# A change to a kernel

A Trainium2 kernel in Tile. Each change is traced through the code before it is run; then its result is given, and at the end why.

## The inputs

From the reference program:

~~~python
kernel_name = 'mk_perceiver_d4_seqx_r4_a4ad10'
~~~

The reference program's inputs, by name, type and shape:

~~~text
x: float32 [2, 256, 256]
ctx_1024: float32 [2, 4096, 256]
L0_xattn_edge_index: int32 [2, 16]
L0_xattn_Wq: float32 [256, 256]
L0_xattn_bq: float32 [256]
L0_xattn_Wk: float32 [256, 256]
L0_xattn_bk: float32 [256]
L0_xattn_Wv: float32 [256, 256]
L0_xattn_bv: float32 [256]
L0_attn_Wq: float32 [256, 256]
L0_attn_bq: float32 [256]
L0_attn_Wk: float32 [256, 256]
L0_attn_bk: float32 [256]
L0_attn_Wv: float32 [256, 256]
L0_attn_bv: float32 [256]
L0_attn_Wo: float32 [256, 256]
L0_attn_bo: float32 [256]
L0_ffn_w_gate: float32 [1024, 256]
L0_ffn_w_up: float32 [1024, 256]
L0_ffn_w_down: float32 [256, 1024]
L1_xattn_Wq: float32 [16, 256, 64]
L1_xattn_bq: float32 [16, 64]
L1_xattn_Wk: float32 [16, 256, 64]
L1_xattn_bk: float32 [16, 64]
L1_xattn_Wv: float32 [16, 256, 64]
L1_xattn_bv: float32 [16, 64]
L1_xattn_Wo: float32 [1024, 256]
L1_xattn_bo: float32 [256]
L1_attn_W_in: float32 [256, 1344]
L1_attn_conv_w: float32 [128, 1, 4]
L1_attn_conv_b: float32 [128]
L1_attn_W_dt: float32 [64, 512]
L1_attn_dt_bias: float32 [512]
L1_attn_A_log: float32 [512, 16]
L1_attn_D: float32 [512]
L1_attn_W_out: float32 [512, 256]
L1_ffn_weight_int8: int8 [256, 256]
L1_ffn_weight_scale: float32 [256, 1]
L1_ffn_bias: float32 [256]
L2_xattn_pe: float32 [512, 64]
L2_xattn_W_in: float32 [256, 256]
L2_xattn_b_in: float32 [256]
L2_xattn_g_ln: float32 [256]
L2_xattn_beta_ln: float32 [256]
L2_xattn_Wp1: float32 [64, 320]
L2_xattn_bp1: float32 [320]
L2_xattn_Wp2: float32 [320, 256]
L2_xattn_bp2: float32 [256]
L2_xattn_a: float32 [1]
L2_xattn_g1: float32 [256]
L2_xattn_be1: float32 [256]
L2_xattn_W1a: float32 [256, 512]
L2_xattn_b1a: float32 [512]
L2_xattn_W1b: float32 [512, 256]
L2_xattn_b1b: float32 [256]
L2_xattn_g2: float32 [256]
L2_xattn_be2: float32 [256]
L2_xattn_W2a: float32 [256, 512]
L2_xattn_b2a: float32 [512]
L2_xattn_W2b: float32 [512, 256]
L2_xattn_b2b: float32 [256]
L2_attn_Wq: float32 [256, 256]
L2_attn_Wk: float32 [256, 256]
L2_attn_Wv: float32 [256, 256]
L2_ffn_norm1_w: float32 [256]
L2_ffn_norm2_w: float32 [256]
L2_ffn_wq: float32 [256, 256]
L2_ffn_wk: float32 [256, 256]
L2_ffn_wv: float32 [256, 256]
L2_ffn_wo: float32 [256, 256]
L2_ffn_router_w: float32 [256, 8]
L2_ffn_sh_gate: float32 [256, 512]
L2_ffn_sh_up: float32 [256, 512]
L2_ffn_sh_down: float32 [512, 256]
L2_ffn_e_gate: float32 [8, 256, 512]
L2_ffn_e_up: float32 [8, 256, 512]
L2_ffn_e_down: float32 [8, 512, 256]
L3_xattn_w_q: float32 [256, 256]
L3_xattn_w_kv: float32 [256, 32]
L3_xattn_w_concat: float32 [256, 256]
L3_attn_gamma: float32 [256]
L3_attn_beta: float32 [256]
L3_attn_Wq: float32 [256, 256]
L3_attn_Wk: float32 [256, 256]
L3_attn_Wv: float32 [256, 256]
L3_attn_Wr: float32 [256, 256]
L3_attn_u_bias: float32 [16, 16]
L3_attn_v_bias: float32 [16, 16]
L3_attn_Wo: float32 [256, 256]
L3_attn_bo: float32 [256]
L3_attn_rel_pos_emb: float32 [2501, 256]
L3_ffn_gate_w: float32 [8, 256]
L3_ffn_gate_b: float32 [8]
L3_ffn_w1: float32 [8, 1024, 256]
L3_ffn_b1: float32 [8, 1024]
L3_ffn_w2: float32 [8, 256, 1024]
L3_ffn_b2: float32 [8, 256]
~~~

## The kernel

This version passes the check below. Parts that the changes do not touch are left out, as marked.

~~~python
from contextlib import ExitStack, contextmanager
from functools import partial
import numpy as np
import concourse.bass as bass
import concourse.tile as tile
from concourse import bass_isa, mybir
from concourse.bass import ds, ts
from concourse.masks import make_identity
F32 = mybir.dt.float32
BF16 = mybir.dt.bfloat16
I8 = mybir.dt.int8
U32 = mybir.dt.uint32
AF = mybir.ActivationFunctionType
ALU = mybir.AluOpType
AX = mybir.AxisListType
PSUM = bass.MemoryType.PSUM
DRAM = bass.MemoryType.DRAM
P = 128
B = 2
L = 256
D = 256
NT = B * L // P
NK = 4096
H = 16
# ... lines 25 to 39 left out
def _rope_tables():
    inv = (1.0 / 10000.0 ** (np.arange(0, 16, 2, dtype=np.float32) / np.float32(16))).astype(np.float32)
    ang = (np.arange(L, dtype=np.float32)[:, None] * inv[None, :]).astype(np.float32)
    both = np.stack([np.cos(ang), np.sin(ang)], 1).astype(np.float32)
    return np.ascontiguousarray(both.reshape(2, P, 2, 8).transpose(1, 0, 2, 3))
def _dft_tables():
# ... lines 46 to 57 left out
    for shift in (0, 1):
# ... lines 59 to 62 left out
        fh.append(_kp(np.concatenate([re, im, re_n]).T.astype(np.float32)))
# ... lines 64 to 81 left out
def _layout(a):
# ... lines 83 to 178 left out
    def packed(parts, axis):
        at, n = {}, 0
        for name, v in parts.items():
            at[name] = (n, v.shape[axis])
            n += v.shape[axis]
        return np.ascontiguousarray(np.concatenate(list(parts.values()), axis)), at
# ... lines 185 to 187 left out
class Perceiver:
# ... lines 189 to 195 left out
        self.wp = pool(name="wp", bufs=4)
        self.sm = pool(name="sm", bufs=4)
# ... lines 198 to 202 left out
        self.ps = ctx.enter_context(self.tc.tile_pool(name=f"ps_{name}", bufs=1, space=PSUM))
        self.n_banks = {"mm": mm, "tr": tr, "acc": acc}
    def col(self, name, i=0):
        at, n = self.col_at[name]
# ... lines 207 to 209 left out
        at, n = self.col_at[name]
        return self.cols[:, at : at + n]
    def row(self, pool, name):
        at, n = self.row_at[name]
# ... lines 214 to 216 left out
    def weight(self, name, i=None):
        src = self.dram[name] if i is None else self.dram[name][i]
# ... lines 219 to 222 left out
        return self.ps.tile(shape, F32, name=f"ps_{tag}", tag=tag, bufs=self.n_banks[tag])
    def acc(self, shape):
        return self.ps.tile(shape, F32, name="acc", tag="acc", bufs=self.n_banks["acc"])
    def evac(self, out, in_):
        self.n_evac += 1
        if self.n_evac % 2:
            self.nc.scalar.copy(out, in_)
        else:
            self.nc.vector.tensor_copy(out, in_)
# ... lines 232 to 234 left out
    def in_order(self, *engines):
        block = self.nc.cur_bb.bb
        start = len(block.instructions)
        yield
        assert self.nc.cur_bb.bb is block
        last = {}
        for i in block.instructions[start:]:
            if i.engine in engines:
                if i.engine in last:
                    self.tc.add_manual_dep(
                        i, last[i.engine].name,
                        mybir.DependencyInfo(mybir.DependencyClass.NoSync, mybir.DependencyReason.DATA),
                        reason="in_order",
                    )
                last[i.engine] = i
# ... lines 250 to 253 left out
    def in_turn(units):
        waiting = None
        for front, back in units:
            got = front()
            if waiting is not None:
                waiting[0](waiting[1])
            waiting = back, got
        waiting[0](waiting[1])
# ... lines 262 to 282 left out
    def rmsnorm(self, x, eps=1e-6):
# ... lines 284 to 286 left out
        for t in range(NT):
            nc.scalar.activation(xn[:, t, :], x[:, t, :], AF.Square, accum_out=ss[:, t : t + 1])
# ... lines 289 to 293 left out
    def to_T(self, x, pool=None, name="xT", gain=None, shift=None, dtype=F32):
# ... lines 295 to 297 left out
        for c in range(c_n):
# ... lines 299 to 301 left out
            if shift is not None:
                nc.vector.tensor_scalar(xT[:, c, :], ps, self.col(gain, c), self.col(shift, c), ALU.mult, ALU.add)
            elif gain is not None:
                nc.vector.tensor_scalar_mul(xT[:, c, :], ps, self.col(gain, c))
            else:
                self.evac(xT[:, c, :], ps)
        return xT
    def linear(self, xT, w, add, out=None):
        y = out if out is not None else self.xp.tile([P, NT, D], F32, name="xres", tag="xres")
        for t in range(NT):
            ps = self.bank([P, D])
            self.mm(ps, [(xT[:, c, ts(t, P)], w[:, c, :]) for c in range(w.shape[1])])
            self.nc.vector.tensor_add(y[:, t, :], ps, add[:, t, :])
# ... lines 315 to 320 left out
    def ctx_chunks(self, pool, b, bufs=None):
        out = []
        for c in range(4):
            t = pool.tile([P, KC, 1024], F32, name="ctxT", tag="ctxT", bufs=bufs)
            self.nc.sync.dma_start(t, self.dram["ctxT"][:, b * 4 + c])
            out.append(t)
        return out
    def ctx_softmax(self, pool, score, scale, shift=None):
        nc = self.nc
        mx = self.sm.tile([P, 8], F32, name="mx", tag="mx")
        halves = []
        for h in range(2):
            s = pool.tile([P, HK], F32, name="S", tag="S")
            for i in range(4):
# ... lines 335 to 337 left out
                first, op = (scale, ALU.mult) if shift is None else (shift, ALU.add)
                nc.vector.tensor_scalar(
                    s[:, ts(i, 512)], ps, first, None, op, ALU.max, accum_out=mx[:, j : j + 1]
                )
            halves.append(s)
        nm = self.sm.tile([P, 1], F32, name="nm", tag="nm")
        nc.vector.tensor_reduce(nm, mx, AX.X, ALU.max, negate=True)
        k = 1.0
        if shift is not None:
            nc.vector.tensor_scalar_mul(nm, nm, scale)
            k = scale
        sums = self.sm.tile([P, 2], F32, name="sums", tag="sums")
        for h in range(2):
            nc.scalar.activation(halves[h], halves[h], AF.Exp, bias=nm, scale=k, accum_out=sums[:, h : h + 1])
        rec = self.sm.tile([P, 1], F32, name="rec", tag="rec")
        nc.vector.tensor_add(rec, sums[:, 0:1], sums[:, 1:2])
        nc.vector.reciprocal(rec, rec)
        return halves, rec
    def weigh(self, pool, halves, steps):
        nc = self.nc
        prev = None
        for g in range(8):
            ps = self.bank([P, 512], "tr")
            for i in range(4):
                k = 4 * g + i
                nc.tensor.transpose(ps[:, ts(i, P)], halves[k // 16][:, ts(k % 16, P)], self.ident)
            pt = pool.tile([P, 512], F32, name="PT", tag="PT")
            self.evac(pt, ps)
            if prev is not None:
                for i in range(4):
                    steps(4 * (g - 1) + i, prev[:, ts(i, P)])
            prev = pt
        for i in range(4):
            steps(28 + i, prev[:, ts(i, P)])
    def l0_xattn(self, x, cpool):
        nc = self.nc
        with ExitStack() as s:
            pool = s.enter_context(self.tc.tile_pool(name="l0x", bufs=1))
            pt_pool = s.enter_context(self.tc.tile_pool(name="l0x_pt", bufs=4))
            sp = s.enter_context(self.tc.tile_pool(name="l0x_s", bufs=4))
# ... lines 378 to 387 left out
            for c in range(KC):
                ps = self.bank([P, NT * P])
                self.mm(ps, [(wk[:, k, ts(c, P)], qT[:, k, :]) for k in range(KC)])
                self.evac(qkT[:, c, :], ps)
# ... lines 392 to 398 left out
            def unit(t, ctx):
# ... lines 400 to 410 left out
                def back(got):
                    halves, rec = got
                    if t % 2 == 0:
                        ctx["rows"] = []
                        for c in range(4):
                            ct = np_.tile([P, 8, D], F32, name="ctx", tag="ctx")
                            nc.sync.dma_start(ct, self.dram["ctx"][:, ds(t // 2 * 32 + c * 8, 8)])
                            ctx["rows"].append(ct)
                    av = self.acc([P, D])
                    self.weigh(
                        pt_pool,
                        halves,
                        lambda k, blk: nc.tensor.matmul(
                            av, blk, ctx["rows"][k // 8][:, k % 8, :], start=k == 0, stop=k == 31
                        ),
                    )
                    nc.vector.tensor_scalar_mul(u[:, t, :], av, rec)
# ... lines 428 to 435 left out
    def proj_heads(self, pool, name, w, xT, biases=(None,)):
        outs = [pool.tile([P, 4, NT * P], F32, name=f"{name}{i}") for i in range(len(biases))]
        for c in range(4):
            ps = self.bank([P, NT * P])
            self.mm(ps, [(w[:, k, ts(c, P)], xT[:, k, :]) for k in range(KC)])
            for o, bias in zip(outs, biases):
                if bias is None:
                    self.evac(o[:, c, :], ps)
                else:
                    one = self.col_at[bias][1] == 1
                    self.nc.vector.tensor_scalar_add(o[:, c, :], ps, self.col(bias, 0 if one else c))
        return outs
    def proj_tokens(self, pool, w, xT, bias=None):
        n = w.shape[2]
        y = pool.tile([P, NT, n], F32, name=f"tok{n}")
        for t in range(NT):
            ps = self.bank([P, n])
            self.mm(ps, [(xT[:, k, ts(t, P)], w[:, k, :]) for k in range(KC)])
            if bias is None:
                self.evac(y[:, t, :], ps)
            else:
                self.nc.vector.tensor_add(y[:, t, :], ps, bias)
        return y
    def proj_values(self, pool, w, xT, bias=None):
# ... lines 460 to 463 left out
        for t in range(NT):
# ... lines 465 to 467 left out
            if bias is None:
                self.evac(v[:, t, :, 0:16], split(ps))
            else:
                nc.vector.tensor_add(v[:, t, :, 0:16], split(ps), split(bias))
        return v
    def rope_heads(self, pool, qk, interleaved):
# ... lines 474 to 478 left out
        with self.tc.tile_pool(name="rope", bufs=4) as rp, self.tc.tile_pool(name="rope2", bufs=2) as rp2:
            padded = []
            for t in range(NT):
# ... lines 482 to 503 left out
                padded.append(pad.rearrange("p (s h) d -> p s (h d)", s=2))
            for s, dst in enumerate((qT, kT)):
                for c in range(4):
# ... lines 507 to 509 left out
                    self.evac(dst[:, c, :], ps)
        return qT, kT
    def heads_back(self, z, zT):
        nc = self.nc
        ps = self.bank([P, 4, P])
        for c in range(4):
            nc.tensor.transpose(ps[:, c, :], zT[:, c, :], self.ident)
        heads = ps.rearrange("p c (r w) -> p (c r) w", w=32)
        rec = self.sm.tile([P, H], F32, name="rech", tag="rech")
        nc.vector.reciprocal(rec, heads[:, :, 16])
        nc.vector.tensor_mul(
            z.rearrange("p (h d) -> p h d", d=16), heads[:, :, 0:16], rec.unsqueeze(2).to_broadcast([P, H, 16])
        )
    @staticmethod
    def steps_in_turn(*its):
        its = list(its)
        while its:
            for it in list(its):
                if next(it, it) is it:
                    its.remove(it)
    def self_attention(self, pool, qT, kT, v, scale):
        nc = self.nc
        z = pool.tile([P, NT, D], F32, name="z")
        with self.tc.tile_pool(name="sa_p", bufs=2) as sp, self.tc.tile_pool(name="sa_pt", bufs=10) as pp:
            def maxima(t):
# ... lines 535 to 538 left out
                for j in range(2):
                    for r in range(4):
# ... lines 541 to 547 left out
                        nc.vector.tensor_reduce(lead[:, ts(j, 2), r], ps, AX.X, ALU.max, negate=True)
# ... lines 549 to 554 left out
            def weighing(b):
                avs = []
                todo = []
                def flush():
                    for c, r, pt in todo:
                        if c % 2 == 0 and r == 0:
                            avs.append(self.acc([P, 2, L]))
# ... lines 562 to 566 left out
                    todo.clear()
                for c in range(4):
                    pts = []
                    for pair in ((0, 1), (2, 3)):
                        tiles = [self.bank([P, 2, L], "tr") for _ in pair]
# ... lines 572 to 578 left out
                        for r, ps in zip(pair, tiles):
                            pt = pp.tile([P, 2, L], F32, name="PT", tag="PT")
                            nc.scalar.activation(pt, ps, AF.Exp, scale=scale)
                            pts.append((c, r, pt))
                        yield
                    flush()
                    todo.extend(pts)
                flush()
                zT = sp.tile([P, 4, L], F32, name="zTs", tag="zTs", bufs=1)
                for i in range(2):
                    self.evac(zT[:, ts(i, 2), :], avs[i])
                for qt in range(2):
                    self.heads_back(z[:, 2 * b + qt, :], zT[:, :, ts(qt, P)])
                yield
            def both(b):
                yield from maxima(2 * b)
                yield from maxima(2 * b + 1)
            self.steps_in_turn(both(0))
            self.steps_in_turn(both(1), weighing(0))
            self.steps_in_turn(weighing(1))
        return z
    def l0_attn(self, x):
        with self.tc.tile_pool(name="l0a", bufs=1) as pool:
            wqk, wv, wo = self.weight("l0a_wqk"), self.weight("l0a_wv"), self.weight("l0a_wo")
            bias = self.row(pool, "l0a_b")
            xnT = self.to_T(self.layernorm(x))
            qk = self.proj_tokens(pool, wqk, xnT, bias[:, 0:512])
            v = self.proj_values(pool, wv, xnT, bias[:, 512:768])
            qT, kT = self.rope_heads(pool, qk, interleaved=False)
            z = self.self_attention(pool, qT, kT, v, 0.25)
            zT = self.to_T(z, pool, "zT")
            return self.linear(zT, wo, self.plus_row(pool, x, bias[:, 768:1024]))
    def ternary(self, pool, name):
# ... lines 612 to 616 left out
        nc.vector.tensor_reduce(part, flat, AX.X, ALU.add, apply_absolute_value=True)
        total = self.sm.tile([P, 1], F32, name="total", tag="total")
        nc.gpsimd.partition_all_reduce(total, part, P, bass_isa.ReduceOp.add)
# ... lines 620 to 623 left out
        nc.vector.tensor_scalar(flat, flat, inv, ROUND, ALU.mult, ALU.add)
# ... lines 625 to 628 left out
    def act_quant(self, x):
        nc = self.nc
        step = self.sm.tile([P, NT], F32, name="step", tag="step")
        nc.vector.tensor_reduce(step, x, AX.X, ALU.max, apply_absolute_value=True)
        nc.vector.tensor_scalar_max(step, step, 1e-5)
        inv = self.sm.tile([P, NT], F32, name="sinv", tag="sinv")
        nc.vector.reciprocal(inv, step)
        nc.vector.tensor_scalar_mul(inv, inv, 127.0)
        nc.vector.tensor_scalar_mul(step, step, 1.0 / 127.0)
        for t in range(NT):
            nc.vector.tensor_scalar(x[:, t, :], x[:, t, :], inv[:, t : t + 1], ROUND, ALU.mult, ALU.add)
            nc.vector.tensor_scalar(x[:, t, :], x[:, t, :], ROUND, -128.0, ALU.subtract, ALU.max)
            nc.vector.tensor_scalar_min(x[:, t, :], x[:, t, :], 127.0)
        return step
    def l0_ffn(self, x):
        nc = self.nc
        with self.tc.tile_pool(name="l0f", bufs=1) as pool, self.tc.tile_pool(name="l0f2", bufs=3) as p2:
# ... lines 646 to 656 left out
            for t in range(NT):
                for j in range(2):
# ... lines 659 to 661 left out
                    g = p2.tile([P, 512], F32, name="gate")
# ... lines 663 to 667 left out
            hT = self.to_T(h, pool, "hqT", dtype=BF16)
            sd = self.sm.tile([P, NT], F32, name="sd", tag="sd")
            nc.vector.tensor_scalar_mul(sd, sh, md)
            y = self.xp.tile([P, NT, D], F32, name="xres", tag="xres")
            for t in range(NT):
                ps = self.bank([P, D])
                self.mm(ps, [(hT[:, k, ts(t, P)], wd[:, k, :]) for k in range(8)])
                nc.vector.scalar_tensor_tensor(y[:, t, :], ps, sd[:, t : t + 1], x[:, t, :], ALU.mult, ALU.add)
            return y
    def l1_xattn(self, x, cpool):
        nc = self.nc
        with ExitStack() as s:
            pool = s.enter_context(self.tc.tile_pool(name="l1x", bufs=1))
            p2 = s.enter_context(self.tc.tile_pool(name="l1x2", bufs=2))
            pt_pool = s.enter_context(self.tc.tile_pool(name="l1x_pt", bufs=10))
            sp = s.enter_context(self.tc.tile_pool(name="l1x_s", bufs=16))
            xnT = self.to_T(self.layernorm(x))
            wq, wk, wv, wo = (self.weight(f"l1x_w{n}") for n in "qkvo")
            rows = self.row(pool, "l1x_b")
            y = self.xp.tile([P, NT, D], F32, name="xres", tag="xres")
            for t in range(NT):
                nc.gpsimd.tensor_add(y[:, t, :], x[:, t, :], rows[:, 1024:1280])
            class Unit:
                def __init__(self, b, c, pr, batch, half):
                    self.b, self.c, self.pr, self.batch, self.half = b, c, pr, batch, half
                    self.s = {}
            def begin(u):
                B_ = u.batch
                if u.c == 0 and u.pr == 0:
                    B_["q"] = []
                    B_["nm"] = p2.tile([P, 2, 2, H], F32, name="nm2", tag="nm2")
                    B_["sum"] = p2.tile([P, 2, 2, H], F32, name="sum2", tag="sum2")
                if u.c == 0:
                    ps = self.bank([P, L], "tr")
                    self.mm(ps, [(wq[:, k, ts(u.pr, P)], xnT[:, k, ts(u.b, L)]) for k in range(KC)])
                    q = pool.tile([P, L], F32, name="qT", tag="qT", bufs=8)
                    nc.vector.tensor_scalar_add(q, ps, self.col("l1x_bq", u.pr))
                    B_["q"].append(q)
                if u.pr == 0:
                    u.half["ctx"] = []
                    for i in range(2):
                        t = cpool.tile([P, KC, 1024], F32, name="ctxT", tag="ctxT", bufs=3)
                        nc.sync.dma_start(t, self.dram["ctxT"][:, u.b * 4 + u.c * 2 + i])
                        u.half["ctx"].append(t)
                u.k = p2.tile([P, HK], F32, name="kT", tag="kT")
            def keys(u, i):
                if i == 0:
                    begin(u)
                ps = self.bank([P, 512], "tr")
                self.mm(
                    ps, [(wk[:, k, ts(u.pr, P)], u.half["ctx"][i // 2][:, k, ts(i % 2, 512)]) for k in range(KC)]
                )
                nc.scalar.activation(u.k[:, ts(i, 512)], ps, AF.Identity, bias=self.col("l1x_bk", u.pr))
            def values(u, g, vector):
                if g == 0:
                    u.v = p2.tile([P, 16, P], F32, name="v", tag="v")
                ps = self.bank([P, 4, P], "tr")
                for i in range(4):
                    kt = 4 * g + i
                    self.mm(
                        ps[:, i, :],
                        [(u.half["ctx"][kt // 8][:, k, ts(kt % 8, P)], wv[:, k, ts(u.pr, P)]) for k in range(KC)],
                    )
                self.copy(vector, u.v[:, ts(g, 4), :], ps)
            def scores(u, qt, step):
                if step == 0:
                    u.mx = p2.tile([P, 2, 4], F32, name="mx2", tag="mx2")
                for j in (2 * step, 2 * step + 1):
                    got = []
                    for hh in range(2):
                        part = slice(64 * hh, 64 * hh + 64)
                        ps = self.bank([P, 512])
                        nc.tensor.matmul(
                            ps, u.batch["q"][u.pr][part, ts(qt, P)], u.k[part, ts(j, 512)], start=True, stop=True
                        )
                        got.append(ps)
                    for hh in range(2):
                        u.s[qt, hh, j] = sp.tile([P, 512], F32, name="S", tag="S")
                        nc.vector.tensor_scalar(
                            u.s[qt, hh, j], got[hh], 1.0, None, ALU.mult, ALU.max,
# ... lines 748 to 764 stand in the diff
                    for hh in range(2):
                        ps = self.bank([P, 4, P], "tr")
                        for i in range(4):
                            nc.tensor.transpose(ps[:, i, :], u.s[qt, hh, j][:, ts(i, P)], self.ident)
                        pt = pt_pool.tile([P, 4, P], F32, name="PT", tag="PT")
                        self.copy(step, pt, ps)
                        pts.append((j, hh, pt))
                return u, qt, step, pts
            def weigh(u, qt, step, pts):
                if step == 0:
                    u.av = self.acc([P, P])
                for n in range(0, 4, 2):
                    for i in range(4):
                        for j, hh, pt in pts[n : n + 2]:
                            part = slice(64 * hh, 64 * hh + 64)
                            kt = 4 * j + i
                            nc.tensor.matmul(
                                u.av[part], u.v[:, kt, part], pt[:, i, :], start=kt == 0, stop=kt == 15
                            )
# ... lines 784 to 792 stand in the diff
                ps = self.bank([P, 2, P], "tr")
                for qt in range(2):
# ... lines 795 to 813 stand in the diff
                    nc.vector.tensor_mul(w[:, c], w[:, c], low)
                shape = [P, 2, 2, 64]
                split = lambda v: v.rearrange("p t (h d) -> p t h d", d=64)
                zn = p2.tile([P, 2, P], F32, name="zn2", tag="zn2")
                nc.vector.tensor_mul(split(zn), split(ps), w[:, 1].unsqueeze(3).to_broadcast(shape))
# ... lines 819 to 831 stand in the diff
                nc.vector.tensor_add(y[:, ts(u.b, 2), :], ps, y[:, ts(u.b, 2), :])
            units = []
            for b in range(B):
                batch = {}
                for c in range(2):
                    half = {}
                    units += [Unit(b, c, pr, batch, half) for pr in range(8)]
            n = len(units)
# ... lines 840 to 846 stand in the diff
                    soon, soon_qt = unit((p + 1) // 2), (p + 1) % 2
# ... lines 848 to 867 stand in the diff
        nc.vector.scalar_tensor_tensor(e, v, -1.0, v, ALU.mult, ALU.max)
        nc.scalar.activation(e, e, AF.Exp, scale=-1.0)
        nc.vector.tensor_scalar_add(q, e, 2.0)
        nc.vector.reciprocal(q, q)
        nc.vector.tensor_mul(e, e, q)
        nc.vector.tensor_mul(q, e, e)
        nc.vector.tensor_scalar_mul(p, q, 1.0 / 15.0)
        for k in range(6, 0, -1):
            nc.vector.scalar_tensor_tensor(p, p, 1.0 / (2 * k + 1), q, ALU.add, ALU.mult)
        nc.vector.scalar_tensor_tensor(p, p, 1.0, e, ALU.add, ALU.mult)
        nc.vector.tensor_scalar_max(v, v, 0.0)
        nc.vector.scalar_tensor_tensor(out, p, 2.0, v, ALU.mult, ALU.add)
    def l1_attn(self, x):
        nc = self.nc
        T = NT * P
        with ExitStack() as s:
            pool = s.enter_context(self.tc.tile_pool(name="l1a", bufs=1))
            p3 = s.enter_context(self.tc.tile_pool(name="l1a3", bufs=3))
            win = pool.tile([P, KC, 1344], F32, name="win")
            nc.sync.dma_start(win, self.dram["l1a_win"])
            wdt = self.weight("l1a_wdt")
            wout = self.weight("l1a_wout")
            mats = {}
            for n in "egfx":
                src = self.dram[f"spread_{n}"]
                mats[n] = pool.tile(list(src.shape), F32, name=f"mat_{n}")
                nc.sync.dma_start(mats[n], src)
            xnT = self.to_T(self.layernorm(x))
            def project(at, n):
                ps = self.bank([n, T])
                self.mm(ps, [(win[:, k, at : at + n], xnT[:, k, :]) for k in range(KC)])
                return ps
            zs = pool.tile([P, 4, T], F32, name="zs")
            for j in range(4):
                nc.scalar.activation(zs[:, j, :], project(j * P, P), AF.Silu)
            xpad = pool.tile([P, B, L + 3], F32, name="xpad")
            nc.gpsimd.memset(xpad[:, :, 0:3], 0.0)
            nc.vector.tensor_copy(xpad[:, :, 3:], project(512, P).rearrange("p (b l) -> p b l", b=B))
            xc = pool.tile([P, B, L], F32, name="xc")
            nc.vector.tensor_scalar_mul(xc, xpad[:, :, 0:L], self.col("conv_w", 0))
            for k in range(1, 4):
                nc.vector.scalar_tensor_tensor(
                    xc, xpad[:, :, k : k + L], self.col("conv_w", k), xc, ALU.mult, ALU.add
                )
            nc.scalar.activation(xc, xc, AF.Silu, bias=self.col("conv_b"))
            bT = pool.tile([P, T], F32, name="bT")
            self.evac(bT, project(640, P))
            cT = pool.tile([P, 4, T], F32, name="cT")
            for j in range(4):
                self.evac(cT[:, j, :], project(768 + j * P, P))
            dtT = pool.tile([64, T], F32, name="dtT")
            self.evac(dtT, project(1280, 64))
            dt2 = self.sm.tile([P, 4], F32, name="dt2", tag="dt2")
            nc.vector.tensor_scalar_mul(dt2, self.colv("dt_bias"), 2.0)
            neg_a = pool.tile([P, 64], F32, name="neg_a")
            nc.scalar.activation(neg_a, self.colv("a_log"), AF.Exp)
            nc.vector.tensor_scalar_mul(neg_a, neg_a, -1.0)
            delta = pool.tile([P, 4, T], F32, name="delta")
            xr = pool.tile([P, 4, T], F32, name="xr")
            for j in range(4):
                ps = self.bank([P, T])
                self.mm(ps, [(wdt[:, ts(j, P)], dtT)])
                nc.vector.tensor_scalar_add(delta[:, j, :], ps, dt2[:, j : j + 1])
                ps = self.bank([P, T])
                self.mm(ps, [(mats["x"][:, ts(j, P)], xc.rearrange("p b l -> p (b l)"))])
                self.evac(xr[:, j, :], ps)
            dx = pool.tile([P, 4, T], F32, name="dx")
            bg = pool.tile([P, 8, T], F32, name="bg")
            self.softplus(delta, delta, dx, bg[:, 0:4, :], bg[:, 4:8, :])
            nc.gpsimd.tensor_mul(dx, delta, xr)
            for g in range(8):
                ps = self.bank([P, T])
                self.mm(ps, [(mats["f"][:, ts(g, P)], bT)])
                self.evac(bg[:, g, :], ps)
            yz = pool.tile([P, 4, T], F32, name="yz")
            for j in range(4):
                ys = self.acc([P, T])
                for i in range(16):
                    pd, px = self.bank([P, T]), self.bank([P, T], "tr")
                    self.mm(pd, [(mats["e"][:, ts(i, P)], delta[:, j, :])])
# ... lines 948 to 950 left out
                    nc.scalar.activation(a, pd, AF.Exp, scale=neg_a[:, n : n + 1])
# ... lines 952 to 954 left out
                    for b in range(B):
                        nc.vector.tensor_tensor_scan(
                            h[:, ts(b, L)], a[:, ts(b, L)], bb[:, ts(b, L)], 0.0, ALU.mult, ALU.add
# ... lines 958 to 962 left out
                nc.vector.scalar_tensor_tensor(
                    yz[:, j, :], xr[:, j, :], self.col("ssm_d", j), ys, ALU.mult, ALU.add
# ... lines 965 to 967 left out
    def l1_ffn(self, x):
        nc = self.nc
        with self.tc.tile_pool(name="l1f", bufs=1) as pool:
# ... lines 971 to 977 left out
            nc.vector.tensor_reduce(part, xn, AX.XY, ALU.max, apply_absolute_value=True)
            step = self.sm.tile([P, 1], F32, name="total", tag="total")
            nc.gpsimd.partition_all_reduce(step, part, P, bass_isa.ReduceOp.max)
            nc.vector.tensor_scalar(step, step, 1.0 / 127.0, 1e-5, ALU.mult, ALU.max)
            inv = self.sm.tile([P, 1], F32, name="winv", tag="winv")
            nc.vector.reciprocal(inv, step)
            nc.vector.tensor_scalar(xn, xn, inv, ROUND, ALU.mult, ALU.add)
# ... lines 985 to 989 left out
            for t in range(NT):
                ps = self.bank([P, D])
                self.mm(ps, [(xT[:, k, ts(t, P)], w[:, k, :]) for k in range(KC)])
                nc.vector.scalar_tensor_tensor(y[:, t, :], ps, step, rows[:, 0:D], ALU.mult, ALU.mult)
                nc.vector.tensor_add(y[:, t, :], y[:, t, :], xb[:, t, :])
            return y
    def ffn2(self, pool, x, gain, shift, wa, ba, wb, row):
# ... lines 997 to 1000 left out
        for c in range(4):
            ps = self.bank([P, NT * P])
            self.mm(ps, [(wa[:, k, ts(c, P)], yT[:, k, :]) for k in range(KC)])
            nc.scalar.activation(hT[:, c, :], ps, AF.Silu, bias=self.col(ba, c))
        out = pool.tile([P, NT, D], F32, name="ffn_out", tag="ffn_out")
        return self.linear(hT, wb, self.plus_row(pool, x, row), out=out)
    def l2_xattn(self, x):
        nc = self.nc
        with ExitStack() as s:
            pool = s.enter_context(self.tc.tile_pool(name="l2x", bufs=1))
            p2 = s.enter_context(self.tc.tile_pool(name="l2x2", bufs=2))
            cc = []
            for b in range(B):
                t = pool.tile([P, KC, 1024], F32, name=f"c{b}")
                nc.sync.dma_start(t, self.dram["ctxT"][:, 4 * b])
                cc.append(t)
# ... lines 1017 to 1030 left out
            for c, n in enumerate((P, P, 64)):
                ps = self.bank([n, 512])
                self.mm(ps, [(wp1[:, c * P : c * P + n], peT)])
                nc.scalar.activation(h1[:n, c, :], ps, AF.Silu, bias=self.col("bp1", c)[:n])
            rate = self.sm.tile([P, 1], F32, name="rate", tag="rate")
            nc.scalar.activation(rate, self.col("decay"), AF.Exp)
            nc.vector.tensor_scalar_mul(rate, rate, -1.0)
            win_t = self.sm.tile([P, 4], F32, name="win_t", tag="win_t")
            nc.scalar.activation(win_t, self.colv("taps"), AF.Exp, scale=rate)
            filt = pool.tile([P, 2, 2, D], F32, name="filt")
            for u in range(2):
                for ph in range(2):
                    ps = self.bank([P, D])
                    cols = ds(2 * P * u + ph, P, step=2)
# ... lines 1045 to 1049 left out
            for c in range(5):
# ... lines 1051 to 1053 left out
                self.evac(fs[:, c], ps)
            zn = pool.tile([P, 16, D], F32, name="zn")
            for u in range(4):
                for b in range(B):
                    ps = self.bank([P, 2, D])
                    for ph in range(2):
                        cols = ds(2 * P * u + ph, P, step=2)
                        self.mm(ps[:, ph, :], [(cc[b][:, k, cols], win[:, k, :]) for k in range(KC)])
                    nc.vector.tensor_add(
                        zn[:, ts(2 * u + b, 2), :], ps, row(0).unsqueeze(1).to_broadcast([P, 2, D])
                    )
            self.layernorm(zn)
            for i in range(16):
                nc.gpsimd.tensor_mul(zn[:, i, :], zn[:, i, :], row(1))
                nc.gpsimd.tensor_add(zn[:, i, :], zn[:, i, :], row(2))
            conv = pool.tile([P, NT, D], F32, name="conv")
            for b in range(B):
                prods = []
                for c in range(2):
                    sp = []
                    for part in range(2):
                        ps = self.bank([P, 2, D])
                        self.mm(
                            ps,
                            [
                                (fz[:, u, ts(2 * part + c, P)], zn[:, ts(2 * u + b, 2), :])
# ... lines 1080 to 1082 left out
                        sp.append(ps)
                    re, im = sp
                    q = [p2.tile([P, 2, D], F32, name=f"q{i}", tag=f"q{i}") for i in range(4)]
# ... lines 1086 to 1092 left out
                    prods.append((q[0], q[2]))
                for t in range(2):
# ... lines 1095 to 1104 left out
                    self.evac(conv[:, 2 * b + t, :], ps)
# ... lines 1106 to 1112 left out
    def l2_attn(self, x):
        with self.tc.tile_pool(name="l2a", bufs=1) as pool:
# ... lines 1115 to 1123 left out
    def l2_ffn(self, x):
        nc = self.nc
        T = NT * P
        with ExitStack() as s:
            pool = s.enter_context(self.tc.tile_pool(name="l2f", bufs=1))
            p2 = s.enter_context(self.tc.tile_pool(name="l2f2", bufs=2))
# ... lines 1130 to 1138 left out
            zT = self.to_T(z, pool, "zT")
            x1 = self.linear(zT, self.weight("l2f_wo"), x0, out=pool.tile([P, NT, D], F32, name="x1"))
# ... lines 1141 to 1145 left out
            for t in range(NT):
                ps = self.bank([P, 8])
                self.mm(ps, [(h2T[:, k, ts(t, P)], router[:, k, :]) for k in range(KC)])
                nm = self.sm.tile([P, 1], F32, name="nm", tag="nm")
                nc.vector.tensor_reduce(nm, ps, AX.X, ALU.max, negate=True)
                pr = self.sm.tile([P, 8], F32, name="probs", tag="probs")
                tot = self.sm.tile([P, 1], F32, name="tot", tag="tot")
                nc.scalar.activation(pr, ps, AF.Exp, bias=nm, accum_out=tot)
                nc.vector.reciprocal(tot, tot)
                nc.vector.tensor_scalar_mul(pr, pr, tot)
                top, at = self.top8(pr)
                w = self.sm.tile([P, 2], F32, name="w2", tag="w2")
                nc.vector.tensor_sub(w[:, 1:2], top[:, 1:2], top[:, 0:1])
                nc.scalar.activation(w[:, 1:2], w[:, 1:2], AF.Exp)
# ... lines 1160 to 1168 left out
            for e in range(9):
                gu = self.weight("l2f_gu", e)
                down = self.weight("l2f_down", e)
                aT = p2.tile([P, 4, T], F32, name="aT")
# ... lines 1173 to 1179 left out
                for t in range(NT):
# ... lines 1181 to 1184 left out
                    else:
                        nc.vector.scalar_tensor_tensor(
                            y[:, t, :], ps, comb[:, t, e - 1 : e], y[:, t, :], ALU.mult, ALU.add
# ... lines 1188 to 1192 left out
        at = self.sm.tile([P, 8], U32, name="at", tag="at")
# ... lines 1194 to 1198 left out
    def l3_xattn(self, x, cpool):
        nc = self.nc
        with ExitStack() as s:
# ... lines 1202 to 1207 left out
            def keys(b):
# ... lines 1209 to 1212 left out
                def one(j):
                    ps = self.bank([P, 512], "tr")
                    self.mm(ps, [(wk[:, k, :], cT[j // 2][:, k, ts(j % 2, 512)]) for k in range(KC)])
                    nc.scalar.activation(kT[:, ts(j, 512)], ps, AF.Identity, bias=self.col("lead"))
                def other(u):
# ... lines 1218 to 1226 left out
                    nc.scalar.activation(vT, ps, AF.Identity, bias=self.col("behind"))
# ... lines 1228 to 1233 left out
                return [partial(one, j) for j in range(8)] + [partial(other, u) for u in range(2)]
# ... lines 1235 to 1240 left out
            def maxima(t, half):
                kT, _ = kv[t // 2]
                mx = self.sm.tile([P, 2, 4, 8], F32, name="mx4", tag="mx4", bufs=2)
                chunks = ts(half, 2)
                for c in range(2):
                    for j in range(8):
                        for pair in PAIRS:
                            def one(c=c, j=j, pair=pair):
                                for r in pair:
# ... lines 1250 to 1255 left out
                                    nc.vector.tensor_reduce(mx[:, c, r, j : j + 1], ps, AX.X, ALU.max)
                            yield one
                def last():
# ... lines 1259 to 1261 left out
                    nc.vector.tensor_reduce(lead, mx, AX.X, ALU.max, negate=True)
# ... lines 1263 to 1269 left out
            todo = []
            def flush(i):
                for av, v, pts in todo:
                    for u, r, pt in pts:
                        kt = 2 * u + i
                        nc.tensor.matmul(av[ts(r, 32), :], v[:, kt, :], pt[:, i, :], start=kt == 0, stop=kt == 31)
                if i == 1:
                    todo.clear()
            def weighing(t, half):
                kT, v = kv[t // 2]
                q = ready.pop((t, half)).rearrange("p c q -> p (c q)")
                got = {}
                for u in range(16):
                    pts = []
                    for pair in (PAIRS[1], PAIRS[0]):
                        def one(u=u, pair=pair, pts=pts):
# ... lines 1286 to 1291 left out
                            for r, ps in zip(pair, tiles):
                                pt = pt_pool.tile([P, 2, 256], F32, name="PT", tag="PT")
                                nc.scalar.activation(pt, ps, AF.Exp, scale=0.25)
                                pts.append((u, r, pt))
                            flush(len(pts) // 4)
                            if len(pts) == 4:
                                if u == 0:
                                    got["av"] = self.acc([P, 256])
                                todo.append((got["av"], v, pts))
                        yield one
                def last():
                    flush(0)
                    flush(1)
                    zT = pool.tile([P, 256], F32, name="zT", tag="zT")
                    nc.vector.tensor_copy(zT, got["av"])
                    ps = self.bank([P, 2, P], "tr")
                    for c in range(2):
                        nc.tensor.transpose(ps[:, c, :], zT[:, ts(c, P)], self.ident)
                    heads = ps.rearrange("p c (r w) -> p (c r) w", w=32)
                    rec = self.sm.tile([P, 8], F32, name="rec8", tag="rec8")
                    nc.vector.reciprocal(rec, heads[:, :, 16])
                    nc.vector.tensor_mul(
                        z[:, t, ts(half, P)].rearrange("p (h d) -> p h d", d=16),
                        heads[:, :, 0:16],
# ... lines 1316 to 1318 left out
            def side_by_side(*its):
                its = [(n, iter(i)) for n, i in its]
                turn = 0
                while its:
                    for it in list(its):
                        if turn % it[0] == 0:
                            f = next(it[1], None)
                            if f is None:
# ... lines 1327 to 1329 left out
                    turn += 1
            side_by_side((2, first), (1, maxima(*groups[0])))
            for n, group in enumerate(groups):
                its = [(1, maxima(*groups[n + 1]))] if n + 1 < len(groups) else []
                its.append((1, weighing(*group)))
                if n == 0:
                    its.append((3, keys(1)))
                side_by_side(*its)
            zT = self.to_T(z, pool, "zTT")
            return self.linear(zT, self.weight("l3x_wo"), x)
    def l3_attn(self, x):
        nc = self.nc
        W = 384
        with ExitStack() as s:
# ... lines 1344 to 1348 left out
            halves = early.enter_context(self.tc.tile_pool(name="l3a2", bufs=2))
# ... lines 1350 to 1356 left out
            for c in range(4):
# ... lines 1358 to 1360 left out
                nc.scalar.activation(qu[:, c, :], ps, AF.Identity, bias=self.col("ub", c))
            shifted = [backs.tile([P, H, L], F32, name="bd_shift", tag="bd_shift") for _ in range(NT)]
            on_way = []
            for t in range(NT):
                at = P if t % 2 == 0 else 0
                for half in range(2):
                    bd = halves.tile([P, 8, W], F32, name="bd", tag="bd")
                    for i in range(8):
# ... lines 1369 to 1374 left out
                        self.evac(bd[:, i, :], ps)
# ... lines 1376 to 1378 left out
                    on_way.append((shifted[t][:, ts(half, 8), :], skewed))
                    if len(on_way) > 2:
                        nc.sync.dma_start(*on_way.pop(0))
# ... lines 1382 to 1388 left out
            sp = s.enter_context(self.tc.tile_pool(name="l3a_s", bufs=2))
            pp = s.enter_context(self.tc.tile_pool(name="l3a_p", bufs=4))
            def weights(t):
                pr = shifted[t]
                nm = self.sm.tile([P, H], F32, name="nmh", tag="nmh")
                for j in range(2):
                    for r in range(4):
                        ps = self.bank([P, 2, L])
                        rows = ts(r, 32)
                        for i in range(2):
                            c = 2 * j + i
                            nc.tensor.matmul(
                                ps[:, i, :], qu[rows, c, ts(t, P)], kT[rows, c, ts(t // 2, L)], start=True, stop=True
                            )
                        two = pr[:, ds(8 * j + r, 2, step=4), :]
                        nc.vector.tensor_add(two, ps, two)
                        yield
                    eight = ts(j, 8)
                    nc.vector.tensor_reduce(nm[:, eight], pr[:, eight, :], AX.X, ALU.max, negate=True)
                    nc.gpsimd.tensor_scalar_mul(nm[:, eight], nm[:, eight], 0.25)
                    for h in range(8 * j, 8 * j + 8):
                        nc.scalar.activation(pr[:, h, :], pr[:, h, :], AF.Exp, bias=nm[:, h : h + 1], scale=0.25)
            def weighing(t):
                pr = shifted[t]
                av = self.acc([P, 4, P])
                last = None
                def weigh(c, r, pt):
                    for i in range(2):
                        for kt in range(2):
                            nc.tensor.matmul(
                                av[ts(r + i, 32), c, :], v[:, t // 2 * 2 + kt, 4 * c + r + i, :], pt[:, i, kt, :],
                                start=kt == 0, stop=kt == 1,
                            )
                for c in range(4):
                    for r in (0, 2):
                        ps = self.bank([P, 2, 2, P], "tr")
                        for i in range(2):
                            for kt in range(2):
                                nc.tensor.transpose(ps[:, i, kt, :], pr[:, 4 * c + r + i, ts(kt, P)], self.ident)
                        pt = pp.tile([P, 2, 2, P], F32, name="PT", tag="PT")
                        self.evac(pt, ps)
                        if last is not None:
                            weigh(*last)
                        last = c, r, pt
                        yield
                weigh(*last)
                zT = sp.tile([P, 4, P], F32, name="zTs", tag="zTs")
                self.evac(zT, av)
                self.heads_back(z[:, t, :], zT)
            self.steps_in_turn(weights(0))
            for t in range(NT):
                self.steps_in_turn(*([weights(t + 1)] if t + 1 < NT else []), weighing(t))
            zT = self.to_T(z)
            return self.linear(zT, self.weight("l3a_wo"), xb)
    def l3_ffn(self, x):
        nc = self.nc
        T = NT * P
        with self.tc.tile_pool(name="l3f", bufs=1) as pool, self.tc.tile_pool(name="l3f2", bufs=2) as p2:
# ... lines 1447 to 1455 left out
            for t in range(NT):
# ... lines 1457 to 1465 left out
                self.evac(pT, ps)
# ... lines 1467 to 1469 left out
            for e in range(8):
                w1, w2 = self.weight("l3f_w1", e), self.weight("l3f_w2", e)
                hT = p2.tile([P, 8, T], F32, name="hT")
                for c in range(8):
                    ps = self.bank([P, T])
                    self.mm(ps, [(w1[:, k, ts(c, P)], xT[:, k, :]) for k in range(KC)])
                    nc.scalar.activation(hT[:, c, :], ps, AF.Relu, bias=self.col("l3f_b1", 8 * e + c))
                for t in range(NT):
                    ps = self.acc([P, D])
                    self.mm(ps, [(hT[:, c, ts(t, P)], w2[:, c, :]) for c in range(8)])
                    nc.vector.scalar_tensor_tensor(
                        y[:, t, :], ps, pick[:, t, e : e + 1], y[:, t, :], ALU.mult, ALU.add
# ... lines 1482 to 1488 left out
def perceiver(tc, dram, out, col_at, row_at, layers=LAYERS):
    with ExitStack() as ctx:
# ... lines 1491 to 1495 left out
        for name in layers:
# ... lines 1497 to 1508 left out
            if name in OVER_CONTEXT:
                with tc.tile_pool(name=f"{name}_ctx", bufs=5) as cpool:
# ... lines 1511 to 1533 left out
~~~

## The check

Each version is built for the chip and then run in the instruction-level simulator with its race detector on. The run must end, and the outputs must be finite and agree with the reference within bounds. A version can fail by a data race, a semaphore race, a deadlock, NaN or inf, wrong values, a read of memory that it has not written, or a refusal by the build. The simulator fills memory that was never written with NaN and refuses most reads of bytes that still belong to an earlier tile. Tile gives a tile its slot at its first write; tiles of one tag take their slots in the order in which the code first writes them, while other ready work may be reordered; a deadlock over slots is found when the kernel is built.

## Change 1, to the kernel above

~~~diff
--- before.py
+++ after.py
@@ -748,17 +748,18 @@
                             accum_out=u.mx[:, hh, j : j + 1],
                         )
                 if step == 1:
-                    heads = ts(u.pr, 2)
-                    nm, sums = u.batch["nm"][:, u.c, qt, heads], u.batch["sum"][:, u.c, qt, heads]
-                    parts = p2.tile([P, 2, 4], F32, name="parts", tag="parts")
-                    nc.vector.tensor_reduce(nm, u.mx, AX.X, ALU.max, negate=True)
-                    for j in range(4):
-                        for hh in range(2):
-                            nc.scalar.activation(
-                                u.s[qt, hh, j], u.s[qt, hh, j], AF.Exp, bias=nm[:, hh : hh + 1],
-                                accum_out=parts[:, hh, j : j + 1],
-                            )
-                    nc.vector.tensor_reduce(sums, parts, AX.X, ALU.add)
+                    nc.vector.tensor_reduce(u.batch["nm"][:, u.c, qt, ts(u.pr, 2)], u.mx, AX.X, ALU.max, negate=True)
+            def weights(u, qt):
+                heads = ts(u.pr, 2)
+                nm, sums = u.batch["nm"][:, u.c, qt, heads], u.batch["sum"][:, u.c, qt, heads]
+                parts = p2.tile([P, 2, 4], F32, name="parts", tag="parts")
+                for j in range(4):
+                    for hh in range(2):
+                        nc.scalar.activation(
+                            u.s[qt, hh, j], u.s[qt, hh, j], AF.Exp, bias=nm[:, hh : hh + 1],
+                            accum_out=parts[:, hh, j : j + 1],
+                        )
+                return lambda: nc.vector.tensor_reduce(sums, parts, AX.X, ALU.add)
             def turn(u, qt, step):
                 pts = []
                 for j in (2 * step, 2 * step + 1):
@@ -784,9 +785,19 @@
                 if step == 1:
                     if qt == 0:
                         u.zc = p2.tile([P, L], F32, name="zc", tag="zc")
-                    self.evac(u.zc[:, ts(qt, P)], u.av)
+                    nc.vector.tensor_copy(u.zc[:, ts(qt, P)], u.av)
                     if qt == 1:
-                        end(u)
+                        if u.c:
+                            todo.append(partial(shares, u))
+                        todo.append(partial(end, u))
+            def shares(u):
+                nm = u.batch["nm"][:, :, :, ts(u.pr, 2)]
+                u.low = self.sm.tile([P, 2, 2], F32, name="low", tag="low")
+                nc.vector.tensor_tensor(u.low, nm[:, 0], nm[:, 1], ALU.min)
+                u.w = self.sm.tile([P, 2, 2, 2], F32, name="wh", tag="wh")
+                for c in range(2):
+                    nc.vector.tensor_sub(u.w[:, c], u.low, nm[:, c])
+                nc.scalar.activation(u.w, u.w, AF.Exp)
             def end(u):
                 if u.c == 0 and u.pr == 0:
                     u.batch["z"] = pool.tile([P, 2, 1024], F32, name="z", tag="z")
@@ -795,19 +806,11 @@
                     nc.tensor.transpose(ps[:, qt, :], u.zc[:, ts(qt, P)], self.ident)
                 z = u.batch["z"][:, :, ts(u.pr, P)]
                 if u.c == 0:
-                    self.evac(z, ps)
+                    nc.vector.tensor_copy(z, ps)
                     return
-                heads = ts(u.pr, 2)
-                nm, sums = u.batch["nm"][:, :, :, heads], u.batch["sum"][:, :, :, heads]
-                both = [P, 2, 2, 2]
-                low = self.sm.tile([P, 2, 2], F32, name="low", tag="low")
-                nc.vector.tensor_tensor(low, nm[:, 0], nm[:, 1], ALU.min)
-                w = self.sm.tile(both, F32, name="wh", tag="wh")
-                for c in range(2):
-                    nc.vector.tensor_sub(w[:, c], low, nm[:, c])
-                nc.scalar.activation(w, w, AF.Exp)
-                tot = self.sm.tile(both, F32, name="tot2", tag="tot2")
-                nc.vector.tensor_mul(tot, w, sums)
+                low, w = u.low, u.w
+                tot = self.sm.tile([P, 2, 2, 2], F32, name="tot2", tag="tot2")
+                nc.vector.tensor_mul(tot, w, u.batch["sum"][:, :, :, ts(u.pr, 2)])
                 nc.vector.tensor_add(low, tot[:, 0], tot[:, 1])
                 nc.vector.reciprocal(low, low)
                 for c in range(2):
@@ -819,13 +822,15 @@
                 nc.gpsimd.tensor_mul(split(z), split(z), w[:, 0].unsqueeze(3).to_broadcast(shape))
                 nc.gpsimd.tensor_add(zn, zn, z)
                 nc.gpsimd.tensor_add(zn, zn, rows[:, ts(u.pr, P)].unsqueeze(1).to_broadcast([P, 2, P]))
-                todo.append((u, zn))
-            def out(u, zn):
+                todo.append(partial(turn_z, u, zn))
+            def turn_z(u, zn):
                 ps = self.bank([P, 2, P], "tr")
                 for qt in range(2):
                     nc.tensor.transpose(ps[:, qt, :], zn[:, qt, :], self.ident)
                 zT = p2.tile([P, L], F32, name="zT", tag="zT")
-                self.evac(zT, ps.rearrange("p t q -> p (t q)"))
+                nc.vector.tensor_copy(zT, ps.rearrange("p t q -> p (t q)"))
+                todo.append(partial(out, u, zT))
+            def out(u, zT):
                 ps = self.bank([P, 2, D], "tr")
                 for qt in range(2):
                     self.mm(ps[:, qt, :], [(zT[:, ts(qt, P)], wo[:, u.pr, :])])
@@ -840,7 +845,9 @@
             todo = []
             unit = lambda i: units[i] if 0 <= i < n else None
             waiting = None
-            with self.in_order(mybir.EngineType.PE):
+            sums = None
+            engines = (mybir.EngineType.PE, mybir.EngineType.DVE, mybir.EngineType.Activation)
+            with self.in_order(*engines):
                 for p in range(-4, 2 * n):
                     i, qt = divmod(p, 2)
                     now = unit(i)
@@ -848,20 +855,25 @@
                     for step in range(2):
                         if soon is not None:
                             scores(soon, soon_qt, step)
+                        if step == 0 and sums is not None:
+                            sums()
+                            sums = None
                         later = unit(i + 1 + qt)
                         if later is not None:
                             keys(later, (2 - 2 * qt) + step)
+                        if todo:
+                            todo.pop(0)()
+                        if step == 1 and soon is not None:
+                            sums = weights(soon, soon_qt)
                         if unit(i + 1) is not None:
                             values(unit(i + 1), 2 * qt + step, step)
                         got = turn(now, qt, step) if now is not None else None
                         if waiting is not None:
                             weigh(*waiting)
                         waiting = got
-                        if step == 0 and todo:
-                            out(*todo.pop(0))
                 weigh(*waiting)
                 while todo:
-                    out(*todo.pop(0))
+                    todo.pop(0)()
             return y
     def softplus(self, out, v, e, q, p):
         nc = self.nc
~~~

### Trace

1. The hunks in order.
- Hunk 1: `scores` keeps the max reduce into `nm`; the Exp passes move to `weights`, which returns the `sums` reduce as a lambda. Tags `S` (16 slots), `parts` (2), `mx2` (2).
- Hunk 2: the `zc` copy goes to DVE; `end` and a new `shares` are queued in `todo`. Tags `zc` (2), `low`, `wh` (4 each), acc bank.
- Hunk 3: `end` copies `z` on DVE and uses `u.low`, `u.w`.
- Hunk 4: `out` splits into `turn_z` and `out`; tag `zT` (2), `zn2` (2), "tr" banks.
- Hunk 5: `in_order` covers PE, DVE, Activation.
- Hunk 6: the loop calls `sums()` at step 0, pops one `todo` entry per step, calls `weights` at step 1.

2. The schedule. `i, qt = divmod(p, 2)`, `soon = unit((p + 1) // 2)`, `soon_qt = (p + 1) % 2`, n = 32. p = -1: soon is unit 0, qt 0, now is None. p = 0: soon is unit 0, qt 1, now is unit 0, qt 0. p = 1: soon is unit 1, qt 0, now is unit 0, qt 1. Scores run one trip ahead of `turn`. `weights` at p step 1 precedes `turn` of the same pair at p+1, so the transposes read exponentiated `S`. `nm` is written in `scores` step 1, earlier in the same step.

3. Is every `sums()` called, and before its reader? The lambda set at p step 1 runs at p+1 step 0. The last soon is at p = 62 (unit 31, qt 1); at p = 63 `unit(32)` is None, and step 0 still runs `sums()`. For unit i both sums are traced by p = 2i+1 step 0. `weigh(i, 1, 1)` runs at p = 2i+2 step 0, so `end` comes later than both. `parts`: one tile per trip, read half a trip later; two slots suffice.

4. The `todo` queue. Time is (p, step); the pop comes before `weigh` in each step. A c = 0 unit i pushes `end` at (2i+2, 0), popped at (2i+2, 1); it returns without pushing. A c = 1 unit pushes four entries in all per four pops. Unit 8: (18,0) pushes shares8, end8; (18,1) shares8; (19,0) end8; (19,1) turn_z8; (20,0) out8, then the push of shares9, end9. The queue empties exactly each time. Unit 15: out15 at (34,0), then end16 pushed and popped at (34,1). Unit 31: the final `weigh(*waiting)` pushes, and `while todo` drains all four. No backlog builds up.

5. Can a slot wait close a cycle now that three engines keep trace order? A first write stalls for ever if its slot is held by a tile whose last reader is traced later and depends on it. Tag by tag:
- `S`: scores at p step 0 add 4 tiles while the 8 of trip p-1 are unread: 12. `turn` step 0 frees 4; step 1 adds 4: 12 again. Within 16.
- `zc`: unit i written from (2i+1, 0), read by `end` at (2i+3, 0) at the latest. Unit i+1 begins at (2i+3, 0). Two live at most, 2 slots.
- `low`, `wh`, `zn2`, `zT`: one live each, by step 4.
- `kT`: keys for unit m run at (2m-3; i = 0, 1) and (2m-2; i = 2, 3); its scores end at (2m, 1). Unit m+2 starts at (2m+1, 0). Two slots hold.
- `v`: unit m written from (2m-2, 0), last read at (2m+2, 0) by `weigh(*waiting)`. Unit m+2 is first written at (2m+2, 0) in `values`, traced before that `weigh`. The write `self.copy(vector, u.v[...], ps)` waits for v of unit m; that `weigh` on PE follows `turn`, whose transposes need a "tr" bank.
- `PT`: 4 waiting plus 4 new, within 10.

6. Following the `v` point. At (2m+2, 0), trace order: values matmuls (PE, tr bank), v copy with `vector` = step = 0, `turn` with four tr banks and `self.copy(step, pt, ps)`, then `weigh(m, 1, 1)`. The body of `self.copy` is left out; both copies get the flag 0, so they go to one engine. With `in_order` on DVE and Activation, each PT copy follows the v copy. The v copy waits for the slot of unit m, freed by `weigh(m, 1, 1)`. On PE that weigh follows all 16 transposes of `turn`. Those need four tr tiles in turn, while the values tile is still held. Their releases are the PT copies, which sit behind the v copy. All five tiles must therefore be live at once for PE to reach `weigh`. In the earlier version only PE was ordered, so the PT copies could pass the stalled v copy and banks recycled.

7. Do five tr banks exist? `n_banks` for this layer is set in lines left out. PSUM has 8 banks per partition, as the Trainium skill's page "PSUM — Partial Sum Buffer" states. `scores` holds two default banks together (`got.append(ps)` twice before the DVE reads); on an ordered PE one bank could still recycle, since the first read does not need the second matmul, but tiles of 512 fp32 fill a bank each. `acc` needs at least 1. With mm 2 and acc 1, tr could be at most 5; with mm 3 or more, or acc 2, tr is at most 4. Five is only reachable in the most lopsided split. With tr ≤ 4 the fourth `turn` tile has no bank: PE waits for a PT copy or the v copy, these wait for `weigh`, and `weigh` waits on PE behind the transpose.

8. First occurrence, with numbers. v0 is written at p = -2, v1 at p = 0, v2 at p = 2 step 0. `waiting` at that point is `turn(unit 0, qt 1, step 1)` from (1, 1), whose `weigh` reads `u.v[:, kt, part]` for kt 8 to 15 of v0. `p2` has `bufs=2` and `u.v = p2.tile([P, 16, P], F32, name="v", tag="v")` gives no override. The cycle closes at p = 2, step 0.

9. Remaining slots. `nm2`/`sum2` have 2 slots for two batches. `qT`, 8 slots: unit 16 `begin` at (29, 0) needs the slot of q of pr 0, last read by unit 8 at p = 16; pr 7 begins at p = 43, after unit 15's scores at p = 30. `ctxT`, 3 slots: `begin` of unit 8 at p = 13 takes one free slot and its second DMA waits for values7 at (13, 1); that tile is first read by keys i = 2 at p = 14. No cycle. `z`, one slot: batch 1 writes at (34, 1), after end15 at (33, 0).

10. Operands and values. The new DVE copies read PSUM and write fp32 SBUF, which is legal. `shares` reads `nm` of both c for its heads, written by scores of units pr and pr+8 earlier. `low` is overwritten only in `end`, after `shares` has used it. The arithmetic is unchanged.

11. Weighing. The data flow and queue are sound. The `v` slot wait of steps 6 to 8 becomes a cycle once the copy engine keeps trace order, unless tr has five banks; bank counts are unseen, and five is an unlikely share of eight. The forecast is a deadlock over slots, found at build, first at p = 2.

Verdict before the run: it deadlocks (chance of passing: 12 in 100).

### Result

The version deadlocked.

~~~text
DeadlockException: Deadlock detected!
Tile w_l1a_wdt_12914 (needed by I-12915, InstDMACopy from kernel.py::220) is waiting for a slot of tag 'w' of pool 'wp' (bufs=4); all of that tag's slots are held by w_l1x_wk_1790, w_l1x_wo_1794, w_l1x_wq_1788, w_l1x_wv_1792.
Tile ctxT_4112 (needed by I-4113, InstDMACopy from kernel.py::710) is waiting for a slot of tag 'ctxT' (without tag= or offset=, a tile's tag is its name) of pool 'l1_xattn_ctx' (bufs=3); all of that tag's slots are held by ctxT_1810, ctxT_1812, ctxT_4110.
Tile v_2266 (needed by I-2276, InstTensorCopy from kernel.py::233) is waiting for a slot of tag 'v' (without tag= or offset=, a tile's tag is its name) of pool 'l1x2' (bufs=2); all of that tag's slots are held by v_1827, v_1951.
Tile ps_tr_2291 (needed by I-2292, InstMatmult from kernel.py::769) is waiting for a slot of tag 'tr' of pool 'ps_l1x' (bufs=3); all of that tag's slots are held by ps_tr_2267, ps_tr_2277, ps_tr_2284.
If the tiles on a line above must be live at the same time, raise bufs= for their tag or give some of them another tag.
  line 1543, in kernel: nc, arrays = build(inputs)
  line 1538, in build: with tile.TileContext(nc) as tc:
~~~

## Trying a fix

Steps 6 to 8 found this fault. `v_2266` finds both `l1x2` slots held by `v_1827` and `v_1951`. `ps_tr_2291` finds all three "tr" banks held: `ps_tr_2267` by the stalled v copy, `ps_tr_2277` and `ps_tr_2284` by PT copies behind it. Tracing `values` after `weigh` frees `v_1827` first, without another slot.

~~~diff
--- before.py
+++ after.py
@@ -866,10 +866,10 @@
                         if step == 1 and soon is not None:
                             sums = weights(soon, soon_qt)
-                        if unit(i + 1) is not None:
-                            values(unit(i + 1), 2 * qt + step, step)
                         got = turn(now, qt, step) if now is not None else None
                         if waiting is not None:
                             weigh(*waiting)
                         waiting = got
+                        if unit(i + 1) is not None:
+                            values(unit(i + 1), 2 * qt + step, step)
                 weigh(*waiting)
                 while todo:
~~~

At (2m+2, 0) the last reader of unit m's v now precedes the first write of unit m+2's v on every ordered engine. Unit i+1's values still end at (2i+1, 1), before its first `weigh`. PT stays at 8 of 10, and `ctxT` is still released before reuse. No space is added. The remaining risk is a hidden fault in left-out lines; the `w` and `ctxT` waits in the message look like consequences of the same stall. Chance of passing: 90 in 100.

The patched version passed the check.

The pass bears out the reorder, and no second fault that the check can see was hidden. It does not test the reading of `ps_tr_2267`, `ps_tr_2277` and `ps_tr_2284`, stated flatly though it rests on the left-out body of `self.copy`. The patch, not run on a chip, cures the fault for the check and keeps the change; the values matmuls lose their place ahead of `turn`. A third v slot might also serve if SBUF has room.

## Why change 1 failed

The last use of the tile that holds a slot must not wait, through data, an engine's trace order or another slot, for the first write of the tile that reuses the slot. A last use that is traced later is safe if it can still run while that write is stalled. Here it cannot: `weigh` stands on PE behind transposes whose banks are released only by copies behind the stalled v copy. That follows from the slot rule of the check and the edges that `in_order` adds. The same trace order stands in the passing kernel, where only PE was ordered, so PT copies could likely pass the stalled v copy.

On a chip. The build stops while the instructions are being ordered, so no program exists and nothing reaches a chip.

The trace in hindsight. Steps 6 to 8 decided it, with the right trip. Step 7 left the bank count open and the message settles it at 3, so the third `turn` tile already finds no bank. Step 6 rested on the left-out `self.copy`.

False: step 9, "its second DMA waits for values7 at (13, 1)": the slot it takes held chunk 0, whose last reader is values7 g = 1 at (12, 1). Step 7, "With mm 3 or more, or acc 2, tr is at most 4" and "Five is only reachable in the most lopsided split": the step had just allowed a single default bank, and with mm 1 the eight banks leave tr up to 6 beside acc 1 and 5 beside acc 2.

To carry over. When a change adds engines to `in_order`, check each tag whose first write is traced before the last read of the tile holding its slot. Then see whether that last read can wait for the first write, directly or through the order of an engine. It can also wait through another slot, in PSUM or in SBUF, whose release stands behind the stalled write: count the tiles of each such tag that must be live between the two against its `bufs`.
